# A change to a kernel

A Trainium2 kernel in raw Bass. Each change is traced through the code before it is run; then its result is given, and at the end why.

## The inputs

From the reference program:

~~~python
kernel_name = 'mk_gps_d2_gnn_r32_b6d010'
~~~

The reference program's inputs, by name, type and shape:

~~~text
x: float32 [625, 256]
src: int32 [20000]
dst: int32 [20000]
L0_gnn_W0: float32 [256, 256]
L0_gnn_a_src0: float32 [256]
L0_gnn_a_dst0: float32 [256]
L0_gnn_b0: float32 [256]
L0_gnn_W1: float32 [256, 256]
L0_gnn_a_src1: float32 [256]
L0_gnn_a_dst1: float32 [256]
L0_gnn_b1: float32 [256]
L0_gnn_W2: float32 [256, 256]
L0_gnn_a_src2: float32 [256]
L0_gnn_a_dst2: float32 [256]
L0_gnn_b2: float32 [256]
L0_gnn_gamma0: float32 [256]
L0_gnn_beta0: float32 [256]
L0_gnn_gamma1: float32 [256]
L0_gnn_beta1: float32 [256]
L0_mix_Wq: float32 [4, 256, 256]
L0_mix_Wk: float32 [4, 256, 256]
L0_mix_Wv: float32 [4, 256, 256]
L0_mix_Wo: float32 [4, 256, 256]
L0_mix_bo: float32 [4, 256]
L0_mix_ln1_g: float32 [4, 256]
L0_mix_ln1_b: float32 [4, 256]
L0_mix_W1: float32 [4, 256, 1024]
L0_mix_b1: float32 [4, 1024]
L0_mix_W2: float32 [4, 1024, 256]
L0_mix_b2: float32 [4, 256]
L0_mix_ln2_g: float32 [4, 256]
L0_mix_ln2_b: float32 [4, 256]
L0_ffn_Wg: float32 [8, 256]
L0_ffn_bg: float32 [8]
L0_ffn_W1: float32 [8, 1024, 256]
L0_ffn_b1: float32 [8, 1024]
L0_ffn_W2: float32 [8, 256, 1024]
L0_ffn_b2: float32 [8, 256]
L1_gnn_W_u: float32 [8, 256]
L1_gnn_b_u: float32 [8]
L1_gnn_W_v: float32 [8, 256]
L1_mix_Wq: float32 [256, 256]
L1_mix_Wk: float32 [256, 256]
L1_mix_Wv: float32 [256, 256]
L1_mix_Wm: float32 [256, 256]
L1_mix_W1: float32 [512, 512]
L1_mix_W2: float32 [512, 256]
L1_mix_g1: float32 [256]
L1_mix_b1: float32 [256]
L1_mix_g2: float32 [256]
L1_mix_b2: float32 [256]
L1_ffn_gate_w: float32 [256, 16]
L1_ffn_gate_b: float32 [16]
L1_ffn_w1: float32 [16, 256, 512]
L1_ffn_b1: float32 [16, 512]
L1_ffn_w2: float32 [16, 512, 256]
L1_ffn_b2: float32 [16, 256]
L1_ffn_gamma: float32 [256]
L1_ffn_beta: float32 [256]
~~~

## The kernel

This version passes the check below. Parts that the changes do not touch are left out, as marked.

~~~python
from contextlib import ExitStack
import concourse.bass as bass
from concourse import mybir
F32 = mybir.dt.float32
BF16 = mybir.dt.bfloat16
F16 = mybir.dt.float16
I32 = mybir.dt.int32
U32 = mybir.dt.uint32
ALU = mybir.AluOpType
ACT = mybir.ActivationFunctionType
AX = mybir.AxisListType
P = 128
N = 625
NT = 5
NP = NT * P
LAST = N - (NT - 1) * P
D = 256
KD = D // P
EDGES = 20000
EP = 125
ET = EDGES // EP
EG = 4
EGN = ET // EG
GAT = 3
DEPTH = 4
HEADS = 8
DH = D // HEADS
FF = 1024
E0, H0 = 8, 1024
E1, H1 = 16, 512
EPS = 1e-5
QK_SCALE = float(DH) ** -0.25
NOEDGE = -1.0e30
ATT_EPS = 1e-6
COLS = {}
_at = 0
for _l in range(GAT):
    COLS["gat_b", _l] = _at; _at += KD
# ... lines 39 to 47 left out
NCOL = _at
ROWS = {}
# ... lines 50 to 56 left out
NROW = _at
def build(nc, t):
    ctx = ExitStack()
    with ctx:
        def sb(name, shape, dt=F32):
            return ctx.enter_context(nc.sbuf_tensor(name, shape, dt))
        def sem(name):
            return ctx.enter_context(nc.semaphore(name))
        ident = sb("ident", [P, P])
        ones = sb("ones", [P, P])
        iota = sb("iota", [P, NP], F16)
        iota_f = sb("iota_f", [P, E1])
# ... lines 69 to 73 left out
        x_mix = sb("x_mix", [P, NT, D])
        x_bias = sb("x_bias", [P, NT, D])
        normed = sb("normed", [P, NT, D])
        normed_T = sb("normed_T", [P, KD, NP])
# ... lines 78 to 103 left out
        row1 = sb("row1", [P, NP])
        row2 = sb("row2", [P, NP])
        prob = sb("prob", [P, NT, NP])
        prob2 = sb("prob2", [P, 2, NP])
        junk = sb("junk", [P, NP])
        bn_st = sb("bn_st", [P, KD, 2, 6])
        bn_mv = sb("bn_mv", [P, KD, 2])
        bn_rstd = sb("bn_rstd", [P, KD])
# ... lines 112 to 114 left out
        WQKVO = KD * D
# ... lines 116 to 119 left out
        v_tok = sb("v_tok", [P, NT, KD, P + 1])
        k_exp = sb("k_exp", [P, KD, NP])
        q_T = sb("q_T", [P, KD, NP])
# ... lines 123 to 129 left out
        hidden = sb("hidden", [P, FF // P, NP])
# ... lines 131 to 134 left out
        top_f = sb("top_f", [P, NT, 8])
        pair = sb("pair", [P, NT, 4])
        comb = sb("comb", [P, NT, E1])
        comb2 = sb("comb2", [P, NT, E1])
        moe_b2 = sb("moe_b2", [E1, 2, D])
        moe_b1 = sb("moe_b1", [P, 2, 64])
        uv_w = sb("uv_w", [P, KD, 2 * HEADS])
        su = sb("su", [P, NT, HEADS])
# ... lines 143 to 149 left out
        flat = lambda ap: ap.rearrange("p a b -> p (a b)")
# ... lines 151 to 154 left out
        hot_dst = flat(att_T[0:EP])[:, NT * ET:NT * ET + EG * P // 2].bitcast(BF16).rearrange("p (u s n) -> p u s n", u=2, s=EG // 2)
        gat_pre = prob[:, 0:KD, :]
        xn_tok = gat_out
        q_tok = normed
        k_tok = flat(att_T[:]).rearrange("p (t d) -> p t d", t=NT)
        comb_T = junk
        head_T = k_exp[0:DH + 1, 0, :]
        xh = mix_w[:, 0:NT * HEADS * (DH + 1)].rearrange("p (t h c) -> p t h c", t=NT, h=HEADS)
        mps = ctx.enter_context(nc.psum_tensor("mps", [P, 6 * 512], F32))
        gps = ctx.enter_context(nc.psum_tensor("gps", [P, 2 * 512], F32))
        def bank(b, n=NP):
            return mps[:, b * 512:b * 512 + n]
        def down_slot(n):
            return (mps[:, (4 + n % 4) * 512:] if n % 4 < 2 else gps[:, (n % 4 - 2) * 512:])[:, 0:D]
        def col(name, l, k):
            c = COLS[name, l] + k
            return cols[:, c:c + 1]
        def row(name, l, n=D):
            return rows[:, ROWS[name, l]:ROWS[name, l] + n]
        def tiles(ap):
            return ap.rearrange("p (t c) -> p t c", t=NT)
        def halves(ap):
            return ap.rearrange("p (t k c) -> p t k c", t=NT, k=KD)
        def expert_up(e, h, u):
            return ff_w1[:, u, 0:KD * h].rearrange("p (k h) -> p k h", k=KD)
        def expert_down(e, h, u):
            return ff_w2[:, u, 0:h // P * D].rearrange("p (j d) -> p j d", j=h // P)
        names = ("x_loaded xpad_zero consts_ready cols_loaded rows_loaded edges_loaded gatw_loaded mixw_loaded "
                 "arows_loaded ffw_loaded0 ffw_loaded1 small_loaded var_ready rstd_ready norm_ready normT_filled "
                 "normT_dve normT_act edge_float in_block_ready block_counts present_ready span_ready hot_ready "
                 "hot_free count_filled count_kept countT_filled countT_kept gatw_ready "
# ... lines 186 to 190 left out
                 "comb_ready combT_filled combT_kept moe_bias_filled moe_ready dve_step act_step pool_step "
                 "uv_filled uv_ready hrow_filled hmax_done hshift_ready hr_filled hexp_ready hexp_used hprob_ready "
                 "hagg_filled hagg_kept hT_filled hT_kept heads_ready qk_min qk_exp qk_ready qk_filled num_filled "
                 "num_kept hr_kept moe_bias_kept moe_down_filled stored").split()
        S = {n: sem("s_" + n) for n in names}
        block = ctx.enter_context(nc.Block())
        @block.sync
        def _(sp):
            sp.wait_ge(S["xpad_zero"], 1)
            sp.dma_start(x_res[:, 0:NT - 1, :], t["x"][0:(NT - 1) * P].rearrange("(t p) d -> p t d", p=P)).then_inc(S["x_loaded"], 16)
            sp.dma_start(x_res[0:LAST, NT - 1, :], t["x"][(NT - 1) * P:N]).then_inc(S["x_loaded"], 16)
            sp.dma_start(edge_i[:, 0, :], t["src"]).then_inc(S["edges_loaded"], 16)
            sp.dma_start(edge_i[:, 1, :], t["dst"]).then_inc(S["edges_loaded"], 16)
            sp.dma_start(cols[:], t["cols"]).then_inc(S["cols_loaded"], 16)
            def load_mix(i):
                if i >= 1:
                    sp.wait_ge(S["proj_filled"], i)
                sp.dma_start(mix_w[:], t["mix1_qkvm"] if i == DEPTH else t["mix_w"][i]).then_inc(S["mixw_loaded"], 16)
            def load_ff(n, up, down):
                if 2 <= n < 2 + DEPTH:
                    sp.wait_ge(S["down_filled"], n - 1)
                elif n == DEPTH + E0 + 2:
                    sp.wait_ge(S["down_filled"], DEPTH + 1)
                elif n >= 2:
                    sp.wait_ge(S["moe_down_filled"], NT * (n - 1 - DEPTH - (n > DEPTH + E0 + 2)))
                sp.dma_start(ff_w1[:, n % 2, 0:up.shape[1]], up).then_inc(S["ffw_loaded%d" % (n % 2)], 16)
                sp.dma_start(ff_w2[:, n % 2, 0:down.shape[1]], down).then_inc(S["ffw_loaded%d" % (n % 2)], 16)
            load_mix(0)
            sp.dma_start(rows[:], t["rows"].broadcast_to([P, NROW])).then_inc(S["rows_loaded"], 16)
            sp.dma_start(gat_w[:, :, :, 0:D], t["gat_w"]).then_inc(S["gatw_loaded"], 16)
            load_ff(0, t["ff_w1"][0], t["ff_w2"][0])
            sp.dma_start(a_rows, t["a_rows"].broadcast_to([P, GAT * 2 * D])).then_inc(S["arows_loaded"], 16)
# ... lines 223 to 232 left out
            load_mix(DEPTH)
            for e in range(2):
                load_ff(DEPTH + e, t["moe0_w1"][e], t["moe0_w2"][e])
            for e in range(2, E0):
                load_ff(DEPTH + e, t["moe0_w1"][e], t["moe0_w2"][e])
            load_ff(DEPTH + E0, t["mix1_w1"], t["mix1_w2"])
            for e in range(E1):
                load_ff(DEPTH + E0 + 1 + e, t["moe1_w1"][e], t["moe1_w2"][e])
            sp.wait_ge(S["moe_ready"], 2)
            sp.dma_start(t["out"][0:(NT - 1) * P].rearrange("(t p) d -> p t d", p=P), normed[:, 0:NT - 1, :]).then_inc(S["stored"], 16)
            sp.dma_start(t["out"][(NT - 1) * P:N], normed[0:LAST, NT - 1, :]).then_inc(S["stored"], 16)
            sp.wait_ge(S["stored"], 32)
        @block.gpsimd
        def _(pool):
            steps = [0]
            def link(ins):
                steps[0] += 1
                ins.then_inc(S["pool_step"], 1)
                pool.wait_ge(S["pool_step"], steps[0])
            def rsqrt(dst, var, eps, n, ready, count):
                pool.wait_ge(S[ready], count)
                link(pool.tensor_scalar(eps, var, EPS, None, ALU.add))
                return pool.tensor_tensor(dst, eps, minus_half[:, 0:n], ALU.pow)
            def norm(n):
                rsqrt(rstd[:], mv[:, :, 1], var_eps[:], NT, "var_ready", n).then_inc(S["rstd_ready"], 1)
            link(pool.memset(x_res[:, NT - 1, :], 0.0))
            pool.sem_inc(S["xpad_zero"], 1)
            pool.memset(ones[:], 1.0)
            pool.memset(minus_half[:], -0.5)
# ... lines 262 to 264 left out
            pool.iota(iota[:], pattern=[[1, NP]], base=0, channel_multiplier=0, allow_small_or_imprecise_dtypes=True)
            pool.iota(iota_f[:], pattern=[[1, E1]], base=0, channel_multiplier=0, allow_small_or_imprecise_dtypes=True)
            pool.iota(group_f[0:1, :], pattern=[[1, EGN]], base=1, channel_multiplier=0, allow_small_or_imprecise_dtypes=True)
            link(pool.memset(headmask[:], 1.0))
            hm = headmask[:].rearrange("p (h e) -> p h e", e=DH)
            link(pool.affine_select(out=hm, in_=hm, compare_op=ALU.is_ge, fill=0.0, base=0,
                                    pattern=[[-DH, P // DH], [0, DH]], channel_multiplier=1))
# ... lines 272 to 282 left out
            for i in range(DEPTH):
                nth += 1
                norm(nth)
                if i == 0:
                    pool.wait_ge(S["rows_loaded"], 16)
                if i > 0:
                    pool.wait_ge(S["x_updated"], 2 * i)
                pool.tensor_tensor(x_bias[:], x_mix[:], row("bo", i)[:, None, :].broadcast_to([P, NT, D]),
                                   ALU.add).then_inc(S["xbias_ready"], 1)
                pool.wait_ge(S["x_updated"], 2 * i + 1)
                pool.tensor_tensor(x_bias[:], x_mix[:], row("ff_b2", i)[:, None, :].broadcast_to([P, NT, D]),
                                   ALU.add).then_inc(S["xbias_ready"], 1)
                nth += 1
                norm(nth)
                if i < GAT - 1:
                    rsqrt(bn_rstd[:], bn_mv[:, :, 1], bn_eps[:], KD, "bnvar_ready", i + 1).then_inc(S["bnrstd_ready"], 1)
            for _ in range(5):
                nth += 1
                norm(nth)
            nth += 1
            norm(nth)
        @block.scalar
        def _(act):
            steps = [0]
            def link(ins):
                steps[0] += 1
                ins.then_inc(S["act_step"], 1)
                act.wait_ge(S["act_step"], steps[0])
            def normT_half(n, dst, g=None, b=None):
                act.wait_ge(S["normT_filled"], 2 * n)
                if g is None:
                    ins = act.activation(dst, bank(2), ACT.Copy)
                else:
                    ins = act.activation(dst, bank(2), ACT.Identity, bias=b, scale=g)
                ins.then_inc(S["normT_act"], 1)
            def up_tile(u, dst, func, bias):
                act.wait_ge(S["up_filled"], u + 1)
                act.activation(dst, bank(2 * (u % 2)), func, bias=bias).then_inc(S["up_kept"], 1)
# ... lines 321 to 378 left out
                    up_tile(FF // P * i + j, hidden[:, j, :], ACT.Gelu, cols[:, COLS["ff_b1", i] + j:COLS["ff_b1", i] + j + 1])
                if i < GAT - 1:
                    gat_turn(i)
            def moe(m, experts, width, u0):
                nonlocal nth
                nth += 1
                normT_half(nth, normed_T[:, 1, :])
                act.wait_ge(S["gdiff_ready"], m + 1)
                act.activation(pair[:, :, 1], pair[:, :, 0], ACT.Exp).then_inc(S["gexp_ready"], 1)
                act.wait_ge(S["combT_filled"], m + 1)
                act.activation(comb_T[0:experts, :], gps[0:experts, 0:NP], ACT.Copy).then_inc(S["combT_kept"], 1)
                act.wait_ge(S["small_loaded"], 16 * 5)
                J = width // P
                for e in range(experts):
                    if e > 0:
                        act.wait_ge(S["moe_down_filled"], NT * (m * E0 + e))
                    for j in range(J):
                        b = e * J + j
                        up_tile(u0 + b, hidden[:, j, :], ACT.Relu, moe_b1[:, m, b:b + 1])
            moe(0, E0, H0, DEPTH * FF // P)
            nth += 1
            normT_half(nth, normed_T[:, 1, :])
            act.wait_ge(S["qk_min"], 1)
            act.activation(q_T[:], q_T[:], ACT.Exp).then_inc(S["qk_exp"], 1)
            act.wait_ge(S["qk_min"], 2)
            act.activation(k_tok[:], k_tok[:], ACT.Exp).then_inc(S["qk_exp"], 1)
            act.wait_ge(S["qv_filled"], 2 * DEPTH + 2)
            act.activation(v_tok[:, :, :, 0:P], halves(bank(3, NT * D)), ACT.Copy, scale=1.0 / N).then_inc(S["v_kept"], 1)
            act.wait_ge(S["qT_filled"], 2 * DEPTH + 2)
            act.activation(att_T[:, 1, :], bank(2), ACT.Copy).then_inc(S["att_act"], 1)
            nth += 1
            normT_half(nth, att_T[:, 1, :], col("m_g1", 0, 1), col("m_b1", 0, 1))
            for j in range(4):
                up_tile(DEPTH * 8 + 64 + j, hidden[:, j, :], ACT.Relu, 0.0)
            for h in range(HEADS):
                for n, dst in enumerate((row1, row2)):
                    act.wait_ge(S["hr_filled"], 2 * h + n + 1)
                    ins = act.activation(dst[:], gps[:, 0:NP], ACT.Copy)
                    ins.then_inc(S["hr_kept"], 1)
                exponentials(GAT + h, su[:, :, h], su2[:, :, h])
                act.wait_ge(S["hagg_filled"], h + 1)
                act.activation(head_T[:], gps[0:DH + 1, 0:NP], ACT.Copy).then_inc(S["hagg_kept"], 1)
            moe(1, E1, H1, DEPTH * 8 + 64 + 4)
        @block.vector
        def _(dve):
            steps = [0]
            def link(ins):
                steps[0] += 1
                ins.then_inc(S["dve_step"], 1)
                dve.wait_ge(S["dve_step"], steps[0])
            norms, turns = [0], [0]
            def normalise(src, dst):
                norms[0] += 1
                for i in range(NT):
                    ins = dve.bn_stats(stats[:, i, :], src[:, i, :])
                link(ins)
                for i in range(NT):
                    ins = dve.bn_aggr(mv[:, i, :], stats[:, i, :])
                ins.then_inc(S["var_ready"], 1)
                dve.wait_ge(S["rstd_ready"], norms[0])
                for i in range(NT):
                    ins = dve.tensor_scalar(dst[:, i, :], src[:, i, :], mv[:, i, 0:1], rstd[:, i:i + 1],
                                            ALU.subtract, ALU.mult)
                return ins
            def normT_half(dst, g=None, b=None):
                turns[0] += 1
                dve.wait_ge(S["normT_filled"], 2 * turns[0] - 1)
                if g is None:
                    ins = dve.tensor_copy(dst, bank(4))
                else:
                    ins = dve.tensor_scalar(dst, bank(4), g, b, ALU.mult, ALU.add)
                ins.then_inc(S["normT_dve"], 1)
# ... lines 451 to 605 left out
            link(dve.tensor_tensor(x_res[:], x_res[:], gat_out[:], ALU.add))
            link(dve.tensor_tensor(x_res[:], x_res[:], row("gat_b2", 0)[:, None, :].broadcast_to([P, NT, D]), ALU.add))
            link(dve.tensor_tensor(x_res[:], x_res[:], x_mix[:], ALU.add))
            down = [0]
            def moe(m, experts, bias, post):
                link(normalise(x_res, normed))
                dve.sem_inc(S["norm_ready"], 1)
                normT_half(normed_T[:, 0, :])
# ... lines 614 to 623 left out
                dve.tensor_copy(top_f[:], top_i[:])
                dve.tensor_tensor(pair[:, :, 0], top[:, :, 1], top[:, :, 0], ALU.subtract).then_inc(S["gdiff_ready"], 1)
                dve.wait_ge(S["gexp_ready"], m + 1)
                link(dve.tensor_scalar(pair[:, :, 0], pair[:, :, 1], 1.0, None, ALU.add))
                link(dve.reciprocal(pair[:, :, 2], pair[:, :, 0]))
                link(dve.tensor_tensor(pair[:, :, 3], pair[:, :, 1], pair[:, :, 2], ALU.mult))
                for i in range(NT):
                    dve.tensor_scalar(comb[:, i, 0:experts], iota_f[:, 0:experts], top_f[:, i, 0:1], pair[:, i, 2:3],
                                      ALU.is_equal, ALU.mult)
                    ins = dve.tensor_scalar(comb2[:, i, 0:experts], iota_f[:, 0:experts], top_f[:, i, 1:2], pair[:, i, 3:4],
                                            ALU.is_equal, ALU.mult)
                link(ins)
                link(dve.tensor_tensor(comb[:, :, 0:experts], comb[:, :, 0:experts], comb2[:, :, 0:experts], ALU.add))
                dve.sem_inc(S["comb_ready"], 1)
                dve.wait_ge(S["moe_bias_filled"], m + 1)
                base = x_res if m == 0 else normed
                link(dve.tensor_tensor(x_mix[:], tiles(mps[:, 0:NT * D]), base[:], ALU.add))
                dve.sem_inc(S["moe_bias_kept"], 1)
                for e in range(experts):
                    for i in range(NT):
                        n = down[0]
                        dve.wait_ge(S["moe_down_filled"], n + 1)
                        ins = dve.scalar_tensor_tensor(out=x_mix[:, i, :], in0=down_slot(n),
                                                       scalar=comb[:, i, e:e + 1], in1=x_mix[:, i, :], op0=ALU.mult, op1=ALU.add)
                        down[0] += 1
                        ins.then_inc(S["down_used"], 1)
                    dve.wait_ge(S["down_used"], down[0])
            moe(0, E0, "bg", None)
            link(normalise(x_mix, xn_tok))
            dve.sem_inc(S["norm_ready"], 1)
            normT_half(normed_T[:, 0, :])
# ... lines 655 to 699 left out
            def wide(name):
                return row(name, 0)[:, None, :].broadcast_to([P, NT, D])
# ... lines 702 to 735 left out
                dve.sem_inc(S["hT_kept"], 1)
                xr = x_res[:].rearrange("p t (c h) -> p t c h", h=HEADS)[:, :, :, h]
                link(dve.tensor_tensor(xr, xr, hout[:], ALU.add))
            moe(1, E1, "gate_b", None)
            link(normalise(x_mix, normed))
            link(dve.tensor_tensor(normed[:], normed[:], wide("gamma_out"), ALU.mult))
            link(dve.tensor_tensor(normed[:], normed[:], wide("beta_out"), ALU.add))
            dve.tensor_tensor(normed[:], normed[:], x_res[:], ALU.add).then_inc(S["moe_ready"], 2)
        @block.tensor
        def _(pe):
            turns = [0]
            def product(out, pairs):
                ins = None
                width = out.shape[-1]
                for c in range(0, width, 512):
                    w = min(512, width - c)
                    for n, (lhsT, rhs) in enumerate(pairs):
                        ins = pe.matmul(out[:, c:c + w], lhsT, rhs[:, c:c + w], start=(n == 0), stop=(n == len(pairs) - 1))
                return ins
# ... lines 755 to 758 left out
            def turn_norm(src):
                turns[0] += 1
                n = turns[0]
                pe.wait_ge(S["norm_ready"], n)
                if n > 1:
                    pe.wait_ge(S["normT_dve"], n - 1)
                    pe.wait_ge(S["normT_act"], n - 1)
                turn(src, 0, bank(4)).then_inc(S["normT_filled"], 1)
                turn(src, 1, bank(2)).then_inc(S["normT_filled"], 1)
            def norm_turned():
                pe.wait_ge(S["normT_dve"], turns[0])
                pe.wait_ge(S["normT_act"], turns[0])
            def part(src, k, i):
                return src[:, k, i * P:(i + 1) * P]
# ... lines 773 to 856 left out
            def up(u0, tiles_, srcs, w):
                for j in range(tiles_):
                    u = u0 + j
                    if u >= 2:
                        pe.wait_ge(S["up_kept"], u - 1)
                    product(bank(2 * (u % 2)), [(w[:, k, j * P:(j + 1) * P], src) for k, src in enumerate(srcs)])\
                        .then_inc(S["up_filled"], 1)
            for i in range(DEPTH):
# ... lines 865 to 904 left out
                if i < GAT:
                    gat_sum(i)
                pe.wait_ge(S["up_kept"], 8 * (i + 1))
                wd = expert_down(i, FF, i % 2)
                for j in range(NT):
                    ins = product(mps[:, j * D:(j + 1) * D], [(part(hidden, h, j), wd[:, h, :]) for h in range(FF // P)])
                ins.then_inc(S["down_filled"], 1)
            def moe(m, experts, width, u0):
                turn_norm(normed)
                norm_turned()
                if m == 0:
                    pe.wait_ge(S["agg_kept"], NT * GAT)
                else:
                    pe.wait_ge(S["hT_kept"], HEADS)
                pe.wait_ge(S["small_loaded"], 16 * 5)
                w = gate_w[:, :, 0:E0] if m == 0 else gate_w[:, :, E0:E0 + E1]
                for i in range(NT):
                    ins = product(gps[:, i * experts:(i + 1) * experts], [(part(normed_T, k, i), w[:, k, :]) for k in range(KD)])
                ins.then_inc(S["gate_filled"], 1)
                pe.wait_ge(S["comb_ready"], m + 1)
                for i in range(NT):
                    ins = pe.transpose(gps[0:experts, i * P:(i + 1) * P], comb[:, i, 0:experts], ident[:])
                ins.then_inc(S["combT_filled"], 1)
                pe.wait_ge(S["combT_kept"], m + 1)
                for i in range(NT):
                    ins = pe.matmul(mps[:, i * D:(i + 1) * D], comb_T[0:experts, i * P:(i + 1) * P], moe_b2[0:experts, m, :],
                                    start=True, stop=True)
                ins.then_inc(S["moe_bias_filled"], 1)
                pe.wait_ge(S["moe_bias_kept"], m + 1)
                J = width // P
                for e in range(experts):
                    n = m * E0 + e
                    r = DEPTH + n + m
                    pe.wait_ge(S["ffw_loaded%d" % (r % 2)], 32 * (r // 2 + 1))
                    up(u0 + e * J, J, [normed_T[:, k, :] for k in range(KD)], expert_up(e, width, r % 2))
                    pe.wait_ge(S["up_kept"], u0 + (e + 1) * J)
                    wd = expert_down(e, width, r % 2)
                    for i in range(NT):
                        c = NT * n + i
                        if c >= 4:
                            pe.wait_ge(S["down_used"], c - 3)
                        product(down_slot(c), [(part(hidden, j, i), wd[:, j, :]) for j in range(J)])\
                            .then_inc(S["moe_down_filled"], 1)
            moe(0, E0, H0, DEPTH * 8)
            turn_norm(xn_tok)
            norm_turned()
            pe.wait_ge(S["mixw_loaded"], 16 * (DEPTH + 1))
# ... lines 952 to 977 left out
            norm_turned()
            pe.wait_ge(S["ffw_loaded0"], 32 * ((DEPTH + E0) // 2 + 1))
            w1 = ff_w1[:, 0, :].rearrange("p (k h) -> p k h", k=4)
            w2 = ff_w2[:, 0, 0:4 * D].rearrange("p (k d) -> p k d", k=4)
            u0 = DEPTH * 8 + 64
            up(u0, 4, [normed_T[:, 0, :], normed_T[:, 1, :], att_T[:, 0, :], att_T[:, 1, :]], w1)
            pe.wait_ge(S["up_kept"], u0 + 4)
            for j in range(NT):
                ins = product(mps[:, j * D:(j + 1) * D], [(part(hidden, h, j), w2[:, h, :]) for h in range(4)])
            ins.then_inc(S["down_filled"], 1)
            pe.wait_ge(S["down_used"], NT * E0)
            for i in range(NT):
                ins = product(gps[:, i * 16:(i + 1) * 16], [(part(normed_T, k, i), uv_w[:, k, :]) for k in range(KD)])
            ins.then_inc(S["uv_filled"], 1)
# ... lines 992 to 1009 left out
                    ins = pe.transpose(gps[:, i * (DH + 1):(i + 1) * (DH + 1)], head_T[:, i * P:(i + 1) * P],
                                       ident[0:DH + 1, 0:DH + 1])
                ins.then_inc(S["hT_filled"], 1)
            moe(1, E1, H1, u0 + 4)
def kernel(**inputs):
    import numpy as np
    import concourse.bacc as bacc
# ... lines 1017 to 1032 left out
        elif n in stacked:
# ... lines 1034 to 1064 left out
    for name, v in arrays.items():
        v = np.ascontiguousarray(v)
        feed["in_" + name] = v
        t[name] = nc.dram_tensor("in_" + name, v.shape, mybir.dt.from_np(v.dtype), kind="ExternalInput").ap()
    t["out"] = nc.dram_tensor("out", (N, D), F32, kind="ExternalOutput").ap()
# ... lines 1070 to 1073 left out
~~~

## The check

Each version is built for the chip and then run in the instruction-level simulator with its race detector on. The run must end, and the outputs must be finite and agree with the reference within bounds. A version can fail by a data race, a semaphore race, a deadlock, NaN or inf, wrong values, a read of memory that it has not written, or a refusal by the build. The simulator fills memory that was never written with NaN and refuses most reads of bytes that still belong to an earlier tile.

## Change 1, to the kernel above

~~~diff
--- before.py
+++ after.py
@@ -32,6 +32,7 @@
 QK_SCALE = float(DH) ** -0.25
 NOEDGE = -1.0e30
 ATT_EPS = 1e-6
+CHUNKS = (2 * N - E1) // P + E1
 COLS = {}
 _at = 0
 for _l in range(GAT):
@@ -105,7 +106,6 @@
         row2 = sb("row2", [P, NP])
         prob = sb("prob", [P, NT, NP])
         prob2 = sb("prob2", [P, 2, NP])
-        junk = sb("junk", [P, NP])
         bn_st = sb("bn_st", [P, KD, 2, 6])
         bn_mv = sb("bn_mv", [P, KD, 2])
         bn_rstd = sb("bn_rstd", [P, KD])
@@ -136,6 +136,17 @@
         pair = sb("pair", [P, NT, 4])
         comb = sb("comb", [P, NT, E1])
         comb2 = sb("comb2", [P, NT, E1])
+        first_hot = sb("first_hot", [P, NT, E1])
+        chosen = sb("chosen", [P, NT, E1])
+        before = sb("before", [P, NT + 1, E1])
+        chunk_n = sb("chunk_n", [P, E1])
+        scan_a = sb("scan_a", [P, E1])
+        scan_b = sb("scan_b", [P, E1])
+        chunk_i = sb("chunk_i", [P, E1], I32)
+        slot = sb("slot", [P, NT, E1])
+        slot_f = sb("slot_f", [P, 2, NT])
+        slot_i = sb("slot_i", [P, 2, NT], I32)
+        below = sb("below", [P, P])
         moe_b2 = sb("moe_b2", [E1, 2, D])
         moe_b1 = sb("moe_b1", [P, 2, 64])
         uv_w = sb("uv_w", [P, KD, 2 * HEADS])
@@ -155,17 +166,21 @@
         hot_dst = flat(att_T[0:EP])[:, NT * ET:NT * ET + EG * P // 2].bitcast(BF16).rearrange("p (u s n) -> p u s n", u=2, s=EG // 2)
         gat_pre = prob[:, 0:KD, :]
         xn_tok = gat_out
+        zero_x = x_bias[:, 0, :]
         q_tok = normed
         k_tok = flat(att_T[:]).rearrange("p (t d) -> p t d", t=NT)
-        comb_T = junk
+        comb_T = row1
+        both = comb2
         head_T = k_exp[0:DH + 1, 0, :]
+        x_chunk = flat(q_T[:])[:, 0:D]
+        xT_chunk = flat(q_T[:])[:, D:2 * D].rearrange("p (k n) -> p k n", k=KD)
+        y_chunk = flat(q_T[:])[:, 2 * D:3 * D]
+        picked = flat(hidden[:])[:, 2 * 1024:2 * 1024 + 2 * NT * D].rearrange("p (s t d) -> p s t d", s=2, t=NT)
         xh = mix_w[:, 0:NT * HEADS * (DH + 1)].rearrange("p (t h c) -> p t h c", t=NT, h=HEADS)
         mps = ctx.enter_context(nc.psum_tensor("mps", [P, 6 * 512], F32))
         gps = ctx.enter_context(nc.psum_tensor("gps", [P, 2 * 512], F32))
         def bank(b, n=NP):
             return mps[:, b * 512:b * 512 + n]
-        def down_slot(n):
-            return (mps[:, (4 + n % 4) * 512:] if n % 4 < 2 else gps[:, (n % 4 - 2) * 512:])[:, 0:D]
         def col(name, l, k):
             c = COLS[name, l] + k
             return cols[:, c:c + 1]
@@ -179,6 +194,8 @@
             return ff_w1[:, u, 0:KD * h].rearrange("p (k h) -> p k h", k=KD)
         def expert_down(e, h, u):
             return ff_w2[:, u, 0:h // P * D].rearrange("p (j d) -> p j d", j=h // P)
+        xs = nc.dram_tensor("expert_in", ((CHUNKS + 1) * P, D), F32, kind="Internal").ap()
+        ys = nc.dram_tensor("expert_out", (CHUNKS * P, D), F32, kind="Internal").ap()
         names = ("x_loaded xpad_zero consts_ready cols_loaded rows_loaded edges_loaded gatw_loaded mixw_loaded "
                  "arows_loaded ffw_loaded0 ffw_loaded1 small_loaded var_ready rstd_ready norm_ready normT_filled "
                  "normT_dve normT_act edge_float in_block_ready block_counts present_ready span_ready hot_ready "
@@ -191,7 +208,9 @@
                  "comb_ready combT_filled combT_kept moe_bias_filled moe_ready dve_step act_step pool_step "
                  "uv_filled uv_ready hrow_filled hmax_done hshift_ready hr_filled hexp_ready hexp_used hprob_ready "
                  "hagg_filled hagg_kept hT_filled hT_kept heads_ready qk_min qk_exp qk_ready qk_filled num_filled "
-                 "num_kept hr_kept moe_bias_kept moe_down_filled stored").split()
+                 "num_kept hr_kept moe_bias_kept "
+                 "chosen_ready ranks_filled slots_ready scattered x_chunk_loaded x_turned xT_kept half_filled "
+                 "half_act half_dve y_filled y_kept slots_written expert_done gathered0 gathered1 gathered2 gathered3 gathered4 stored").split()
         S = {n: sem("s_" + n) for n in names}
         block = ctx.enter_context(nc.Block())
         @block.sync
@@ -202,6 +221,10 @@
             sp.dma_start(edge_i[:, 0, :], t["src"]).then_inc(S["edges_loaded"], 16)
             sp.dma_start(edge_i[:, 1, :], t["dst"]).then_inc(S["edges_loaded"], 16)
             sp.dma_start(cols[:], t["cols"]).then_inc(S["cols_loaded"], 16)
+            sp.dma_start(xs.rearrange("(c p) d -> p c d", p=P), zero_x[:, None, :].broadcast_to([P, CHUNKS + 1, D]))\
+              .then_inc(S["slots_written"], 16)
+            sp.dma_start(ys.rearrange("(c p) d -> p c d", p=P), zero_x[:, None, :].broadcast_to([P, CHUNKS, D]))\
+              .then_inc(S["slots_written"], 16)
             def load_mix(i):
                 if i >= 1:
                     sp.wait_ge(S["proj_filled"], i)
@@ -211,8 +234,6 @@
                     sp.wait_ge(S["down_filled"], n - 1)
                 elif n == DEPTH + E0 + 2:
                     sp.wait_ge(S["down_filled"], DEPTH + 1)
-                elif n >= 2:
-                    sp.wait_ge(S["moe_down_filled"], NT * (n - 1 - DEPTH - (n > DEPTH + E0 + 2)))
                 sp.dma_start(ff_w1[:, n % 2, 0:up.shape[1]], up).then_inc(S["ffw_loaded%d" % (n % 2)], 16)
                 sp.dma_start(ff_w2[:, n % 2, 0:down.shape[1]], down).then_inc(S["ffw_loaded%d" % (n % 2)], 16)
             load_mix(0)
@@ -233,11 +254,40 @@
             load_mix(DEPTH)
             for e in range(2):
                 load_ff(DEPTH + e, t["moe0_w1"][e], t["moe0_w2"][e])
-            for e in range(2, E0):
-                load_ff(DEPTH + e, t["moe0_w1"][e], t["moe0_w2"][e])
-            load_ff(DEPTH + E0, t["mix1_w1"], t["mix1_w2"])
-            for e in range(E1):
-                load_ff(DEPTH + E0 + 1 + e, t["moe1_w1"][e], t["moe1_w2"][e])
+            expert_w = ([(t["moe0_w1"][e], t["moe0_w2"][e]) for e in range(E0)] + [(t["mix1_w1"], t["mix1_w2"])]
+                        + [(t["moe1_w1"][e], t["moe1_w2"][e]) for e in range(E1)])
+            no, turned, written = (sp.alloc_register("sp_" + n) for n in ("chunk", "turned", "written"))
+            sp.reg_mov(no, 0)
+            sp.reg_mov(turned, 0)
+            sp.reg_mov(written, 32)
+            def load_chunk(row):
+                sp.dma_start(x_chunk, xs[bass.ds(row, P), :]).then_inc(S["x_chunk_loaded"], 16)
+            def moe(m, experts):
+                sp.wait_ge(S["scattered"], 16 * 2 * NT * (m + 1))
+                at = sp.alloc_register("sp_slot%d" % m)
+                sp.reg_mov(at, 0)
+                load_chunk(0)
+                sp.reg_add(turned, turned, 1)
+                for e in range(experts):
+                    n = sp.value_load(chunk_i[0:1, e:e + 1], min_val=1, max_val=NT)
+                    with sp.Fori(0, n):
+                        sp.reg_add(no, no, 1)
+                        sp.reg_add(at, at, P)
+                        sp.reg_add(written, written, 16)
+                        here = sp.snap(at, min_val=P, max_val=CHUNKS * P)
+                        sp.wait_ge(S["x_turned"], sp.snap(turned))
+                        load_chunk(here)
+                        sp.reg_add(turned, turned, 1)
+                        sp.wait_ge(S["y_kept"], sp.snap(no))
+                        sp.dma_start(ys[bass.ds(here - P, P), :], y_chunk).then_inc(S["slots_written"], 16)
+                    r = DEPTH + m * (E0 + 1) + e + 2
+                    if r < DEPTH + len(expert_w) and r != DEPTH + E0 + 2:
+                        load_ff(r, *expert_w[r - DEPTH])
+                sp.wait_ge(S["slots_written"], sp.snap(written))
+                sp.sem_inc(S["expert_done"], 1)
+            moe(0, E0)
+            load_ff(DEPTH + E0 + 2, *expert_w[E0 + 2])
+            moe(1, E1)
             sp.wait_ge(S["moe_ready"], 2)
             sp.dma_start(t["out"][0:(NT - 1) * P].rearrange("(t p) d -> p t d", p=P), normed[:, 0:NT - 1, :]).then_inc(S["stored"], 16)
             sp.dma_start(t["out"][(NT - 1) * P:N], normed[0:LAST, NT - 1, :]).then_inc(S["stored"], 16)
@@ -255,6 +305,7 @@
                 return pool.tensor_tensor(dst, eps, minus_half[:, 0:n], ALU.pow)
             def norm(n):
                 rsqrt(rstd[:], mv[:, :, 1], var_eps[:], NT, "var_ready", n).then_inc(S["rstd_ready"], 1)
+            pool.memset(zero_x, 0.0)
             link(pool.memset(x_res[:, NT - 1, :], 0.0))
             pool.sem_inc(S["xpad_zero"], 1)
             pool.memset(ones[:], 1.0)
@@ -265,6 +316,9 @@
             pool.iota(iota[:], pattern=[[1, NP]], base=0, channel_multiplier=0, allow_small_or_imprecise_dtypes=True)
             pool.iota(iota_f[:], pattern=[[1, E1]], base=0, channel_multiplier=0, allow_small_or_imprecise_dtypes=True)
             pool.iota(group_f[0:1, :], pattern=[[1, EGN]], base=1, channel_multiplier=0, allow_small_or_imprecise_dtypes=True)
+            link(pool.memset(below[:], 1.0))
+            pool.affine_select(out=below[:], in_=below[:], compare_op=ALU.is_gt, fill=0.0, base=0,
+                               pattern=[[1, P]], channel_multiplier=-1)
             link(pool.memset(headmask[:], 1.0))
             hm = headmask[:].rearrange("p (h e) -> p h e", e=DH)
             link(pool.affine_select(out=hm, in_=hm, compare_op=ALU.is_ge, fill=0.0, base=0,
@@ -285,6 +339,7 @@
                 norm(nth)
                 if i == 0:
                     pool.wait_ge(S["rows_loaded"], 16)
+                    pool.wait_ge(S["slots_written"], 32)
                 if i > 0:
                     pool.wait_ge(S["x_updated"], 2 * i)
                 pool.tensor_tensor(x_bias[:], x_mix[:], row("bo", i)[:, None, :].broadcast_to([P, NT, D]),
@@ -296,9 +351,27 @@
                 norm(nth)
                 if i < GAT - 1:
                     rsqrt(bn_rstd[:], bn_mv[:, :, 1], bn_eps[:], KD, "bnvar_ready", i + 1).then_inc(S["bnrstd_ready"], 1)
-            for _ in range(5):
+            def exchange(m):
+                pool.wait_ge(S["slots_written"], 32)
+                pool.wait_ge(S["slots_ready"], m + 1)
+                for s in range(2):
+                    for i in range(NT):
+                        n = P if i < NT - 1 else LAST
+                        pool.indirect_dma_start(xs, bass.IndirectOffsetOnAxis(ap=slot_i[0:n, s, i:i + 1], axis=0), normed[0:n, i, :],
+                                                None).then_inc(S["scattered"], 16)
+                pool.wait_ge(S["expert_done"], m + 1)
+                for i in range(NT):
+                    for s in range(2):
+                        n = P if i < NT - 1 else LAST
+                        pool.indirect_dma_start(picked[0:n, s, i, :], None, ys,
+                                                bass.IndirectOffsetOnAxis(ap=slot_i[0:n, s, i:i + 1], axis=0)).then_inc(S["gathered%d" % i], 16)
+            nth += 1
+            norm(nth)
+            exchange(0)
+            for _ in range(4):
                 nth += 1
                 norm(nth)
+            exchange(1)
             nth += 1
             norm(nth)
         @block.scalar
@@ -379,7 +452,7 @@
                     up_tile(FF // P * i + j, hidden[:, j, :], ACT.Gelu, cols[:, COLS["ff_b1", i] + j:COLS["ff_b1", i] + j + 1])
                 if i < GAT - 1:
                     gat_turn(i)
-            def moe(m, experts, width, u0):
+            def moe(m, experts, width):
                 nonlocal nth
                 nth += 1
                 normT_half(nth, normed_T[:, 1, :])
@@ -388,14 +461,22 @@
                 act.wait_ge(S["combT_filled"], m + 1)
                 act.activation(comb_T[0:experts, :], gps[0:experts, 0:NP], ACT.Copy).then_inc(S["combT_kept"], 1)
                 act.wait_ge(S["small_loaded"], 16 * 5)
-                J = width // P
+                act.wait_ge(S["slots_ready"], m + 1)
+                Q = width // P // 4
                 for e in range(experts):
-                    if e > 0:
-                        act.wait_ge(S["moe_down_filled"], NT * (m * E0 + e))
-                    for j in range(J):
-                        b = e * J + j
-                        up_tile(u0 + b, hidden[:, j, :], ACT.Relu, moe_b1[:, m, b:b + 1])
-            moe(0, E0, H0, DEPTH * FF // P)
+                    n = act.value_load(chunk_i[0:1, e:e + 1], min_val=1, max_val=NT)
+                    with act.Fori(0, n):
+                        for h in range(2):
+                            act.reg_add(halves_no, halves_no, 1)
+                            act.wait_ge(S["half_filled"], act.snap(halves_no))
+                            for q in range(Q):
+                                j = 2 * h * Q + q
+                                ins = act.activation(hidden[:, j, 0:P], mps[:, 1024 * h + q * P:1024 * h + (q + 1) * P], ACT.Relu,
+                                                     bias=moe_b1[:, m, e * 4 * Q + j:e * 4 * Q + j + 1])
+                            ins.then_inc(S["half_act"], 1)
+            halves_no = act.alloc_register("act_half")
+            act.reg_mov(halves_no, 0)
+            moe(0, E0, H0)
             nth += 1
             normT_half(nth, normed_T[:, 1, :])
             act.wait_ge(S["qk_min"], 1)
@@ -409,7 +490,7 @@
             nth += 1
             normT_half(nth, att_T[:, 1, :], col("m_g1", 0, 1), col("m_b1", 0, 1))
             for j in range(4):
-                up_tile(DEPTH * 8 + 64 + j, hidden[:, j, :], ACT.Relu, 0.0)
+                up_tile(DEPTH * 8 + j, hidden[:, j, :], ACT.Relu, 0.0)
             for h in range(HEADS):
                 for n, dst in enumerate((row1, row2)):
                     act.wait_ge(S["hr_filled"], 2 * h + n + 1)
@@ -418,7 +499,7 @@
                 exponentials(GAT + h, su[:, :, h], su2[:, :, h])
                 act.wait_ge(S["hagg_filled"], h + 1)
                 act.activation(head_T[:], gps[0:DH + 1, 0:NP], ACT.Copy).then_inc(S["hagg_kept"], 1)
-            moe(1, E1, H1, DEPTH * 8 + 64 + 4)
+            moe(1, E1, H1)
         @block.vector
         def _(dve):
             steps = [0]
@@ -606,8 +687,7 @@
             link(dve.tensor_tensor(x_res[:], x_res[:], gat_out[:], ALU.add))
             link(dve.tensor_tensor(x_res[:], x_res[:], row("gat_b2", 0)[:, None, :].broadcast_to([P, NT, D]), ALU.add))
             link(dve.tensor_tensor(x_res[:], x_res[:], x_mix[:], ALU.add))
-            down = [0]
-            def moe(m, experts, bias, post):
+            def moe(m, experts, width, bias):
                 link(normalise(x_res, normed))
                 dve.sem_inc(S["norm_ready"], 1)
                 normT_half(normed_T[:, 0, :])
@@ -628,6 +708,8 @@
                 link(dve.reciprocal(pair[:, :, 2], pair[:, :, 0]))
                 link(dve.tensor_tensor(pair[:, :, 3], pair[:, :, 1], pair[:, :, 2], ALU.mult))
                 for i in range(NT):
+                    dve.tensor_scalar(first_hot[:, i, 0:experts], iota_f[:, 0:experts], top_f[:, i, 0:1], None, ALU.is_equal)
+                    dve.tensor_scalar(chosen[:, i, 0:experts], iota_f[:, 0:experts], top_f[:, i, 1:2], None, ALU.is_equal)
                     dve.tensor_scalar(comb[:, i, 0:experts], iota_f[:, 0:experts], top_f[:, i, 0:1], pair[:, i, 2:3],
                                       ALU.is_equal, ALU.mult)
                     ins = dve.tensor_scalar(comb2[:, i, 0:experts], iota_f[:, 0:experts], top_f[:, i, 1:2], pair[:, i, 3:4],
@@ -635,20 +717,81 @@
                 link(ins)
                 link(dve.tensor_tensor(comb[:, :, 0:experts], comb[:, :, 0:experts], comb2[:, :, 0:experts], ALU.add))
                 dve.sem_inc(S["comb_ready"], 1)
+                ch, fh = chosen[:, :, 0:experts], first_hot[:, :, 0:experts]
+                valid = v_tok[:, NT - 1, 0, P:P + 1]
+                link(dve.tensor_tensor(both[:, :, 0:experts], ch, fh, ALU.add))
+                link(dve.tensor_scalar(both[:, NT - 1, 0:experts], both[:, NT - 1, 0:experts], valid, None, ALU.mult))
+                dve.sem_inc(S["chosen_ready"], 1)
+                dve.wait_ge(S["ranks_filled"], m + 1)
+                link(dve.memset(before[:, 0, :], 0.0))
+                within = gps[:, 0:NT * experts].rearrange("p (t e) -> p t e", t=NT)
+                totals = gps[:, 512:512 + NT * experts].rearrange("p (t e) -> p t e", t=NT)
+                for i in range(NT):
+                    link(dve.tensor_tensor(before[:, i + 1, 0:experts], before[:, i, 0:experts], totals[:, i, :], ALU.add))
+                n = before[:, NT, 0:experts]
+                link(dve.tensor_scalar(chunk_n[:, 0:experts], n, float(P), 1.0, ALU.is_gt, ALU.add))
+                for k in range(2, NT):
+                    link(dve.scalar_tensor_tensor(out=chunk_n[:, 0:experts], in0=n, scalar=float(P * k), in1=chunk_n[:, 0:experts],
+                                                  op0=ALU.is_gt, op1=ALU.add))
+                dve.tensor_copy(chunk_i[:, 0:experts], chunk_n[:, 0:experts])
+                link(dve.memset(scan_a[:, 0:1], 0.0))
+                link(dve.tensor_scalar(scan_a[:, 1:experts], chunk_n[:, 0:experts - 1], float(P), None, ALU.mult))
+                a, b, d = scan_a, scan_b, 1
+                while d < experts:
+                    dve.tensor_copy(b[:, 0:d], a[:, 0:d])
+                    link(dve.tensor_tensor(b[:, d:experts], a[:, d:experts], a[:, 0:experts - d], ALU.add))
+                    a, b, d = b, a, 2 * d
+                sl = slot[:, :, 0:experts]
+                link(dve.tensor_tensor(sl, within, before[:, 0:NT, 0:experts], ALU.add))
+                link(dve.tensor_tensor(sl, sl, a[:, None, 0:experts].broadcast_to([P, NT, experts]), ALU.add))
+                for k, hot in enumerate((fh, ch)):
+                    link(dve.tensor_tensor(hot, hot, sl, ALU.mult))
+                    link(dve.tensor_reduce(slot_f[:, k, :], hot, AX.X, ALU.add))
+                link(dve.tensor_copy(slot_i[:], slot_f[:]))
+                dve.sem_inc(S["slots_ready"], 1)
                 dve.wait_ge(S["moe_bias_filled"], m + 1)
                 base = x_res if m == 0 else normed
                 link(dve.tensor_tensor(x_mix[:], tiles(mps[:, 0:NT * D]), base[:], ALU.add))
                 dve.sem_inc(S["moe_bias_kept"], 1)
+                Q = width // P // 4
+                def keep_turned(turn):
+                    dve.wait_ge(S["x_turned"], turn)
+                    dve.tensor_copy(xT_chunk, gps[:, 0:D].rearrange("p (k n) -> p k n", k=KD)).then_inc(S["xT_kept"], 1)
+                dve.reg_add(turned_no, turned_no, 1)
+                keep_turned(dve.snap(turned_no))
                 for e in range(experts):
-                    for i in range(NT):
-                        n = down[0]
-                        dve.wait_ge(S["moe_down_filled"], n + 1)
-                        ins = dve.scalar_tensor_tensor(out=x_mix[:, i, :], in0=down_slot(n),
-                                                       scalar=comb[:, i, e:e + 1], in1=x_mix[:, i, :], op0=ALU.mult, op1=ALU.add)
-                        down[0] += 1
-                        ins.then_inc(S["down_used"], 1)
-                    dve.wait_ge(S["down_used"], down[0])
-            moe(0, E0, "bg", None)
+                    n = dve.value_load(chunk_i[0:1, e:e + 1], min_val=1, max_val=NT)
+                    with dve.Fori(0, n):
+                        for h in range(2):
+                            dve.reg_add(halves_no, halves_no, 1)
+                            dve.wait_ge(S["half_filled"], dve.snap(halves_no))
+                            for q in range(Q):
+                                j = (2 * h + 1) * Q + q
+                                c = 1024 * h + 512 + q * P
+                                ins = dve.tensor_scalar(hidden[:, j, 0:P], mps[:, c:c + P],
+                                                        moe_b1[:, m, e * 4 * Q + j:e * 4 * Q + j + 1], 0.0, ALU.add, ALU.max)
+                            ins.then_inc(S["half_dve"], 1)
+                        dve.reg_add(turned_no, turned_no, 1)
+                        keep_turned(dve.snap(turned_no))
+                        dve.reg_add(chunk_no, chunk_no, 1)
+                        dve.reg_add(stored_no, stored_no, 16)
+                        dve.wait_ge(S["y_filled"], dve.snap(chunk_no))
+                        dve.wait_ge(S["slots_written"], dve.snap(stored_no))
+                        dve.tensor_copy(y_chunk, gps[:, 512:512 + D]).then_inc(S["y_kept"], 1)
+                for i in range(NT):
+                    dve.wait_ge(S["gathered%d" % i], 32 * (m + 1))
+                    n = P if i < NT - 1 else LAST
+                    for k in range(2):
+                        link(dve.scalar_tensor_tensor(out=x_mix[0:n, i, :], in0=picked[0:n, k, i, :], scalar=pair[0:n, i, 2 + k:3 + k],
+                                                      in1=x_mix[0:n, i, :], op0=ALU.mult, op1=ALU.add))
+            halves_no = dve.alloc_register("dve_half")
+            turned_no = dve.alloc_register("dve_turned")
+            chunk_no = dve.alloc_register("dve_chunk")
+            stored_no = dve.alloc_register("dve_stored")
+            for r in (halves_no, turned_no, chunk_no):
+                dve.reg_mov(r, 0)
+            dve.reg_mov(stored_no, 16)
+            moe(0, E0, H0, "bg")
             link(normalise(x_mix, xn_tok))
             dve.sem_inc(S["norm_ready"], 1)
             normT_half(normed_T[:, 0, :])
@@ -736,7 +879,7 @@
                 dve.sem_inc(S["hT_kept"], 1)
                 xr = x_res[:].rearrange("p t (c h) -> p t c h", h=HEADS)[:, :, :, h]
                 link(dve.tensor_tensor(xr, xr, hout[:], ALU.add))
-            moe(1, E1, "gate_b", None)
+            moe(1, E1, H1, "gate_b")
             link(normalise(x_mix, normed))
             link(dve.tensor_tensor(normed[:], normed[:], wide("gamma_out"), ALU.mult))
             link(dve.tensor_tensor(normed[:], normed[:], wide("beta_out"), ALU.add))
@@ -909,7 +1052,7 @@
                 for j in range(NT):
                     ins = product(mps[:, j * D:(j + 1) * D], [(part(hidden, h, j), wd[:, h, :]) for h in range(FF // P)])
                 ins.then_inc(S["down_filled"], 1)
-            def moe(m, experts, width, u0):
+            def moe(m, experts, width):
                 turn_norm(normed)
                 norm_turned()
                 if m == 0:
@@ -930,22 +1073,55 @@
                     ins = pe.matmul(mps[:, i * D:(i + 1) * D], comb_T[0:experts, i * P:(i + 1) * P], moe_b2[0:experts, m, :],
                                     start=True, stop=True)
                 ins.then_inc(S["moe_bias_filled"], 1)
+                pe.wait_ge(S["chosen_ready"], m + 1)
+                pe.matmul(gps[:, 0:NT * experts], below[:], both[:, :, 0:experts],
+                          start=True, stop=True)
+                pe.matmul(gps[:, 512:512 + NT * experts], ones[:], both[:, :, 0:experts], start=True, stop=True)\
+                    .then_inc(S["ranks_filled"], 1)
                 pe.wait_ge(S["moe_bias_kept"], m + 1)
                 J = width // P
+                Q = J // 4
+                def turn_chunk(loaded):
+                    pe.wait_ge(S["x_chunk_loaded"], loaded)
+                    for k in range(KD):
+                        ins = pe.transpose(gps[:, k * P:(k + 1) * P], x_chunk[:, k * P:(k + 1) * P], ident[:])
+                    ins.then_inc(S["x_turned"], 1)
+                pe.reg_add(loaded_no, loaded_no, 16)
+                turn_chunk(pe.snap(loaded_no))
+                pe.reg_add(kept_no, kept_no, 1)
                 for e in range(experts):
-                    n = m * E0 + e
-                    r = DEPTH + n + m
+                    r = DEPTH + m * (E0 + 1) + e
                     pe.wait_ge(S["ffw_loaded%d" % (r % 2)], 32 * (r // 2 + 1))
-                    up(u0 + e * J, J, [normed_T[:, k, :] for k in range(KD)], expert_up(e, width, r % 2))
-                    pe.wait_ge(S["up_kept"], u0 + (e + 1) * J)
-                    wd = expert_down(e, width, r % 2)
-                    for i in range(NT):
-                        c = NT * n + i
-                        if c >= 4:
-                            pe.wait_ge(S["down_used"], c - 3)
-                        product(down_slot(c), [(part(hidden, j, i), wd[:, j, :]) for j in range(J)])\
-                            .then_inc(S["moe_down_filled"], 1)
-            moe(0, E0, H0, DEPTH * 8)
+                    wu, wd = expert_up(e, width, r % 2), expert_down(e, width, r % 2)
+                    n = pe.value_load(chunk_i[0:1, e:e + 1], min_val=1, max_val=NT)
+                    with pe.Fori(0, n):
+                        pe.wait_ge(S["xT_kept"], pe.snap(kept_no))
+                        for h in range(2):
+                            pe.reg_add(free_no, free_no, 1)
+                            free = pe.snap(free_no)
+                            pe.wait_ge(S["half_act"], free)
+                            pe.wait_ge(S["half_dve"], free)
+                            for q in range(2 * Q):
+                                c = 1024 * h + 512 * (q // Q) + (q % Q) * P
+                                ins = product(mps[:, c:c + P], [(wu[:, k, (2 * h * Q + q) * P:(2 * h * Q + q + 1) * P], xT_chunk[:, k, :])
+                                                                for k in range(KD)])
+                            ins.then_inc(S["half_filled"], 1)
+                        pe.reg_add(loaded_no, loaded_no, 16)
+                        turn_chunk(pe.snap(loaded_no))
+                        pe.reg_add(kept_no, kept_no, 1)
+                        both_no = pe.snap(free_no) + 2
+                        pe.wait_ge(S["half_act"], both_no)
+                        pe.wait_ge(S["half_dve"], both_no)
+                        product(gps[:, 512:512 + D], [(hidden[:, j, 0:P], wd[:, j, :]) for j in range(J)])\
+                            .then_inc(S["y_filled"], 1)
+            loaded_no = pe.alloc_register("pe_loaded")
+            kept_no = pe.alloc_register("pe_kept")
+            free_no = pe.alloc_register("pe_free")
+            pe.sem_inc(S["half_act"], 2)
+            pe.sem_inc(S["half_dve"], 2)
+            for r in (loaded_no, kept_no, free_no):
+                pe.reg_mov(r, 0)
+            moe(0, E0, H0)
             turn_norm(xn_tok)
             norm_turned()
             pe.wait_ge(S["mixw_loaded"], 16 * (DEPTH + 1))
@@ -979,13 +1155,12 @@
             pe.wait_ge(S["ffw_loaded0"], 32 * ((DEPTH + E0) // 2 + 1))
             w1 = ff_w1[:, 0, :].rearrange("p (k h) -> p k h", k=4)
             w2 = ff_w2[:, 0, 0:4 * D].rearrange("p (k d) -> p k d", k=4)
-            u0 = DEPTH * 8 + 64
+            u0 = DEPTH * 8
             up(u0, 4, [normed_T[:, 0, :], normed_T[:, 1, :], att_T[:, 0, :], att_T[:, 1, :]], w1)
             pe.wait_ge(S["up_kept"], u0 + 4)
             for j in range(NT):
                 ins = product(mps[:, j * D:(j + 1) * D], [(part(hidden, h, j), w2[:, h, :]) for h in range(4)])
             ins.then_inc(S["down_filled"], 1)
-            pe.wait_ge(S["down_used"], NT * E0)
             for i in range(NT):
                 ins = product(gps[:, i * 16:(i + 1) * 16], [(part(normed_T, k, i), uv_w[:, k, :]) for k in range(KD)])
             ins.then_inc(S["uv_filled"], 1)
@@ -1010,7 +1185,7 @@
                     ins = pe.transpose(gps[:, i * (DH + 1):(i + 1) * (DH + 1)], head_T[:, i * P:(i + 1) * P],
                                        ident[0:DH + 1, 0:DH + 1])
                 ins.then_inc(S["hT_filled"], 1)
-            moe(1, E1, H1, u0 + 4)
+            moe(1, E1, H1)
 def kernel(**inputs):
     import numpy as np
     import concourse.bacc as bacc
~~~

### Trace

1. Hunks in order.
- `CHUNKS` = (1250-16)//128+16 = 25.
- `junk` is dropped (2560 bytes per partition). Eleven tiles are added: 320+320+384+64+64+64+64+320+40+40+512 = 2192 bytes.
- Aliases: `zero_x` in `x_bias`, `comb_T` in `row1`, `both` in `comb2`, three chunk tiles in `q_T`, `picked` in `hidden`.
- DRAM `xs` has 26*128 rows and `ys` 25*128. There are nineteen new semaphores, and `moe_down_filled` goes.
- SP: zero fills, no `moe_down_filled` wait in `load_ff`, chunk loops.
- Pool: `zero_x`, `below`, `exchange`.
- ACT, DVE, PE: expert loops over `chunk_i` trips; `up` ids renumbered; the `down_used` wait removed.

2. Zero fill. `pool.memset(zero_x, 0.0)` is unlinked, followed by the linked `x_res` memset and `sem_inc(S["xpad_zero"], 1)`. Can SP read `zero_x` early? Each Q7 core takes instructions in order, and the linked memset completes only when all eight cores finish, so the earlier one has finished too. Pool overwrites `x_bias` only after `pool.wait_ge(S["slots_written"], 32)`, which needs both fills. Closed.

3. Slot arithmetic. `affine_select` keeps j-p > 0, so `below[k,m]` is 1 for k<m, and the matmul gives the count of earlier rows in the tile. `ones` gives tile totals, summed in `before[:, 1..5]`. `chunk_n` = 1 + (n>128)+(n>256)+(n>384)+(n>512), range 1 to 5. `scan_a` starts as 0, 128*c0, 128*c1...; doubling with d=1,2,4(,8) gives exclusive bases. Padded rows are zeroed by `valid`; the column's fill is left out, so its being 1 for real and 0 for padded rows cannot be shown. Counts then sum to 1250. Sixteen experts use at most 16+1234//128 = 25 chunks, eight fewer. The final lookahead row is 25*128, inside 26*128. Each DVE input pair has at most one PSUM operand. Every dependent pair has a `link`; `chunk_i`'s copy precedes linked instructions.

4. Scatter and gather. Every token's two slots are unique, so the skill's duplicate-index hazard does not arise. Scatter waits `slots_ready` and 32 of `slots_written`; SP waits 160, then 320, of `scattered`, the full sum. Unscattered rows hold zeros or, at m=1, finite old rows. Gather waits `expert_done`, raised after `slots_written` reaches 32+16*chunks. Each tile has its own semaphore and DVE waits 32, then 64. Rows 113 to 127 of the last tile are neither gathered nor read.

5. Who else uses `picked`? It spans flat columns 2048 to 4607 of `hidden`'s 5120. With H0, `hidden[:, 4, 0:P]` sits at 2560, inside it. Does the gather race with the PE reading it? `expert_done` follows all stores, each after `y_kept`, which follows `y_filled`, which follows those matmuls. Mix1 later writes `hidden` columns 0 to 2559, only after DVE has read `picked` and signalled `norm_ready` through the normalisation. Closed.

6. SP and load counts, first trip at m=0. `load_chunk(0)`, turned=1. PE waits `x_chunk_loaded` 16, transposes, `x_turned`=1. In the loop SP waits 1, loads row 128, turned=2, waits `y_kept` 1, stores rows 0 to 127. PE waits 32 for the next turn. Is `x_chunk` overwritten early? Each load follows the previous `x_turned`, so one load is in flight. After T chunks, T+1 loads and turns have happened; at m=1 SP, PE and DVE all move to T+2. The m=1 load has no explicit `x_turned` wait, but DVE consumed turn T+1 before finishing moe(0), and the m=1 scatter follows DVE. No cycle.

7. Halves. PE adds 2 to `half_act` and `half_dve` before any chunk. Chunk 1 waits 1 and 2; after them `both_no` = 4, that is two real completions on each engine. Chunk 2 half 0 waits 3: half 0 of chunk 1 is drained. Could ACT's increments satisfy waits meant for PE's? ACT increments only after `half_filled`, which follows PE's own increments in program order. Middle chunk 5: free 9 and 10, `both_no` 12, ten halves done plus 2. At m=1 the counters carry on.

8. PSUM. Half h uses banks 2h (ACT) and 2h+1 (DVE) of `mps`, with Q*128 ≤ 256 columns each. The Trainium skill's PSUM page requires engines to be kept apart by bank; ACT and DVE read different banks and PE refills only after both counts. Groups in one bank run one after another, so a clearing start loses no open sum. `gps` bank 0 holds the turned chunk, bank 1 `y`. Does `y` of chunk 2 overwrite an unread bank 1? PE waits chunk 2's `half_dve`, issued by DVE after its copy of `y` 1; DVE is in order, so that closes. The next transpose into bank 0 follows `xT_kept` at the loop head. Rank matmuls use both `gps` banks after `combT_kept`; DVE's read of them precedes `moe_bias_kept`, awaited before the first turn.

9. SBUF chunk buffers. `xT_chunk` is rewritten by DVE after `half_filled` of half 1, so the up matmuls are over. `hidden` of chunk 2 is written after `half_filled` 3, which PE issues after chunk 1's down product; the skill's TensorE page says matmuls complete in program order. `y_chunk` of chunk 2 waits `slots_written` 48: two fills plus store 1, the only contributors possible. Middle chunk k waits 16+16k.

10. Weights. Removing the `moe_down_filled` wait: after expert e's last `y_kept`, SP loads r+2 of the same parity. m=0, e=0 loads 6 into buffer 0; e=6 loads 12 (mix1), e=7 loads 13. Load 14 waits `down_filled` 5, after mix1's down product. m=1, e=0 loads 15 over 13; the last is 28 at e=13. PE waits 32*(r//2+1): r=13 needs 224, the seventh odd load. All agree.

11. Remaining reads. ACT waits `slots_ready` before `value_load`; PE has `moe_bias_kept`, SP has `scattered`. DVE's `moe_b1` read follows `gate_filled`, which PE raises after `small_loaded` 80. Pool norms: 1, exchange, 4, exchange, 1 equals the old six, and the fifth is moe(1)'s. `up` ids now run 32 to 35 on both PE and ACT, matching `up_kept` without the expert increments. The dropped `down_used` wait is covered, as `turn_norm(xn_tok)` follows DVE's last read of `gps`. `comb_T` in `row1` needs 16 partitions and is written by ACT after the heads have finished with it.

12. Weighing. No fault emerges. The riskiest new access is the DVE rewrite of `xT_chunk` and PE's rewrite of `gps` bank 1 inside the dynamic loops; `dve.wait_ge(S["half_filled"], ...)` and `pe.wait_ge(S["half_dve"], both_no)` close them. The remaining doubt is the unseen fill of `valid` and the builder's acceptance of register waits. The forecast is a pass.

Verdict before the run: it passes the check (chance of passing: 77 in 100).

### Result

The version passed the check.

## Why change 1 passed

A near version failed with a semaphore race:

~~~text
SemaphoreRace: DVE (I-4073) waits for semaphore $222 s_gathered >= 32, which can be met by Pool (I-1254) (incremented it to 16), Pool (I-1257) (incremented it to 32) and also by Pool (I-1278) (incremented it to 144), Pool (I-1281) (incremented it to 160): on hardware the wait may pass after either.
~~~

From that version to this one:

~~~diff
--- before.py
+++ after.py
@@ -211,5 +211,5 @@
                  "num_kept hr_kept moe_bias_kept "
                  "chosen_ready ranks_filled slots_ready scattered x_chunk_loaded x_turned xT_kept half_filled "
-                 "half_act half_dve y_filled y_kept slots_written expert_done gathered stored").split()
+                 "half_act half_dve y_filled y_kept slots_written expert_done gathered0 gathered1 gathered2 gathered3 gathered4 stored").split()
         S = {n: sem("s_" + n) for n in names}
         block = ctx.enter_context(nc.Block())
@@ -365,5 +365,5 @@
                         n = P if i < NT - 1 else LAST
                         pool.indirect_dma_start(picked[0:n, s, i, :], None, ys,
-                                                bass.IndirectOffsetOnAxis(ap=slot_i[0:n, s, i:i + 1], axis=0)).then_inc(S["gathered"], 16)
+                                                bass.IndirectOffsetOnAxis(ap=slot_i[0:n, s, i:i + 1], axis=0)).then_inc(S["gathered%d" % i], 16)
             nth += 1
             norm(nth)
@@ -780,5 +780,5 @@
                         dve.tensor_copy(y_chunk, gps[:, 512:512 + D]).then_inc(S["y_kept"], 1)
                 for i in range(NT):
-                    dve.wait_ge(S["gathered"], 32 * (NT * m + i + 1))
+                    dve.wait_ge(S["gathered%d" % i], 32 * (m + 1))
                     n = P if i < NT - 1 else LAST
                     for k in range(2):
~~~

The place that could most easily have broken is the end of `exchange`. Pool issues ten gathers with no wait between them, while DVE consumes `picked` tile by tile.

In the near version all ten added 16 to one `gathered`, and DVE waited for `32 * (NT * m + i + 1)`. Only tile 0 of m=0 waits for 32, so I-4073 is that wait. The message says it could be met by the increments to 16 and 32, or by those to 144 and 160, the ninth and tenth gathers. The Trainium skill's DMA page gives the rule: DMAs finish independently across engines, and when several in flight share a semaphore, an intermediate count does not say whose data landed. DVE could then read `picked` for tile 0 before it arrived.

Here `then_inc(S["gathered%d" % i], 16)` gives each tile its own semaphore with two contributors per MoE layer. `dve.wait_ge(S["gathered%d" % i], 32 * (m + 1))` is their full sum. The gathers of m=1 cannot add early: they follow `expert_done` 2, which needs DVE past its m=0 waits. The run passed; chip behaviour was not run.

The trace in hindsight. The forecast was right. Step 4 decided it: each tile has its own semaphore, "DVE waits 32, then 64", the full sum of two gathers. It does not spell out why one shared count would fail, and step 12 ranks other accesses as riskier.



Step 3 left the fill of `valid` open, and step 12 the builder's acceptance of register waits; the pass settles both for this check. Step 11 rests partly on left-out lines for the `gate_filled` wait and the order of the norms; the printed wait on `moe_bias_filled` already puts DVE's `moe_b1` read after `small_loaded` 80.

To carry over. When several DMAs are in flight together and a consumer waits for them piece by piece, check that each increment a wait does not count is ordered after that wait or after the increments it counts; otherwise a running partial count on a shared semaphore does not identify which DMA landed.
